# Expert FFN stage: index copies moved from the Pool to the Vector engine, and completion tracking of the accumulating row scatters reworked

A Trainium2 kernel in raw Bass, reviewed for correctness before it was run.

## The reference

~~~python
import numpy as np
import jax
import jax.numpy as jnp
def _softmax(x, axis=-1):
    return jax.nn.softmax(x, axis=axis)
def _gelu(x):
    return jax.nn.gelu(x, approximate=True)
def _silu(x):
    return jax.nn.silu(x)
def _sigmoid(x):
    return jax.nn.sigmoid(x)
def _layernorm(x, axis=-1, eps=1e-05):
    m = jnp.mean(x, axis=axis, keepdims=True)
    v = jnp.var(x, axis=axis, keepdims=True)
    return (x - m) / jnp.sqrt(v + eps)
def _scatter_add(tgt, idx, src, axis=0):
    return tgt.at[idx].add(src)
def _segment_sum(src, seg, n):
    return jax.ops.segment_sum(src, seg, n)
kernel_name = 'mk_gnn_ffn_d1_gnn_r8_941657'
def setup_inputs(seed: int=0):
    np.random.seed(seed)
    _w = jnp.asarray
    def _rec_inputs():
        import jax
        import jax.numpy as jnp
        _gk = jax.random.key(seed)
        x = -8.776e-05 + 1 * jax.random.normal(jax.random.fold_in(_gk, 1), (6250, 256), jnp.float32)
        _s = jax.random.randint(jax.random.fold_in(_gk, 2), (100000,), 0, 6250, jnp.int32)
        _d = jax.random.randint(jax.random.fold_in(_gk, 3), (100000,), 0, 6250, jnp.int32)
        _loop = jnp.arange(6250, dtype=jnp.int32)
        src = jnp.concatenate([_s, _d, _loop])
        dst = jnp.concatenate([_d, _s, _loop])
        _o = jnp.argsort(dst, stable=True)
        src = src[_o]
        dst = dst[_o]
        edge_type_32 = jax.random.randint(jax.random.fold_in(_gk, 12), (206250,), 0, 32, jnp.int32)
        edge_weight1 = jax.random.uniform(jax.random.fold_in(_gk, 13), (206250, 1), jnp.float32, 0.0, 0.999998)
        return (x, src, dst, edge_type_32, edge_weight1)
    x, src, dst, edge_type_32, edge_weight1 = _rec_inputs()
    def _L0_gnn_setup():
        import jax, jax.numpy as jnp
        import numpy as np
        N_NODES = 2500
        N_EDGES = 40000
        IN_DIM = 256
        OUT_DIM = 256
        NUM_RELS = 32
        NUM_BASES = 8
        key = jax.random.key(seed)
        k1, k2, k3, k4, k5, k6, k7 = jax.random.split(key, 7)
        h = jax.random.normal(k1, (N_NODES, IN_DIM), dtype=jnp.float32)
        src = jax.random.randint(k2, (N_EDGES,), 0, N_NODES, dtype=jnp.int32)
        dst = jax.random.randint(k3, (N_EDGES,), 0, N_NODES, dtype=jnp.int32)
        rel_type = jax.random.randint(k4, (N_EDGES,), 0, NUM_RELS, dtype=jnp.int32)
        norm = jax.random.uniform(k5, (N_EDGES, 1), dtype=jnp.float32)
        scale_w = np.sqrt(2.0) * np.sqrt(6.0 / (IN_DIM + OUT_DIM))
        bases = jax.random.uniform(k6, (NUM_BASES, IN_DIM, OUT_DIM), dtype=jnp.float32, minval=-scale_w, maxval=scale_w)
        scale_c = np.sqrt(2.0) * np.sqrt(6.0 / (NUM_RELS + NUM_BASES))
        w_comp = jax.random.uniform(k7, (NUM_RELS, NUM_BASES), dtype=jnp.float32, minval=-scale_c, maxval=scale_c)
        return {'h': h, 'src': src, 'dst': dst, 'rel_type': rel_type, 'norm': norm, 'bases': bases, 'w_comp': w_comp}
    _L0_gnn_all = _L0_gnn_setup()
    _L0_gnn_in = {k: v for k, v in _L0_gnn_all.items() if k in ('bases', 'w_comp')}
    del _L0_gnn_all
    def _L0_ffn_setup():
        import jax, jax.numpy as jnp
        import numpy as np
        B, S, D, E, H, K = (4, 512, 256, 8, 512, 2)
        key = jax.random.key(seed)
        ks = jax.random.split(key, 6)
        x = jax.random.normal(ks[0], (B, S, D), jnp.float32)
        Wg = jax.random.normal(ks[1], (D, E), jnp.float32) * 0.02
        bg = jnp.zeros((E,), jnp.float32)
        W1 = jax.random.normal(ks[2], (E, D, H), jnp.float32) * 0.02
        b1 = jnp.zeros((E, H), jnp.float32)
        W2 = jax.random.normal(ks[3], (E, H, D), jnp.float32) * 0.02
        b2 = jnp.zeros((E, D), jnp.float32)
        return {'x': x, 'Wg': Wg, 'bg': bg, 'W1': W1, 'b1': b1, 'W2': W2, 'b2': b2}
    _L0_ffn_all = _L0_ffn_setup()
    _L0_ffn_in = {k: v for k, v in _L0_ffn_all.items() if k in ('Wg', 'bg', 'W1', 'b1', 'W2', 'b2')}
    del _L0_ffn_all
    return {'x': x, 'src': src, 'dst': dst, 'edge_type_32': edge_type_32, 'edge_weight1': edge_weight1, 'L0_gnn_bases': _L0_gnn_in['bases'], 'L0_gnn_w_comp': _L0_gnn_in['w_comp'], 'L0_ffn_Wg': _L0_ffn_in['Wg'], 'L0_ffn_bg': _L0_ffn_in['bg'], 'L0_ffn_W1': _L0_ffn_in['W1'], 'L0_ffn_b1': _L0_ffn_in['b1'], 'L0_ffn_W2': _L0_ffn_in['W2'], 'L0_ffn_b2': _L0_ffn_in['b2']}
def reference(x, src, dst, edge_type_32, edge_weight1, L0_gnn_bases, L0_gnn_w_comp, L0_ffn_Wg, L0_ffn_bg, L0_ffn_W1, L0_ffn_b1, L0_ffn_W2, L0_ffn_b2):
    import jax
    import jax.numpy as jnp
    def _L0_gnn_ref(h, src, dst, rel_type, norm, bases, w_comp):
        import jax, jax.numpy as jnp
        import numpy as np
        N_NODES = 2500
        N_EDGES = 40000
        IN_DIM = 256
        OUT_DIM = 256
        NUM_RELS = 32
        NUM_BASES = 8
        weight = jnp.einsum('rb,bio->rio', w_comp, bases)
        xw = jnp.einsum('ni,rio->nro', h, weight)
        msg = xw[src, rel_type] * norm
        out = jax.ops.segment_sum(msg, dst, num_segments=h.shape[0])
        return jax.nn.relu(out)
    def _L0_ffn_ref(x, Wg, bg, W1, b1, W2, b2):
        import jax, jax.numpy as jnp
        import numpy as np
        B, S, D, E, H, K = (4, 512, 256, 8, 512, 2)
        Bv, Sv, Dv = x.shape
        gate_scores = x @ Wg + bg
        _, idx = jax.lax.top_k(gate_scores, K)
        mask = jax.nn.one_hot(idx, E, dtype=x.dtype).sum(axis=-2)
        xf = x.reshape(-1, Dv)
        mf = mask.reshape(-1, E)
        h = jax.nn.gelu(jnp.einsum('td,edh->teh', xf, W1) + b1[None], approximate=False)
        y = jnp.einsum('teh,ehd->ted', h, W2) + b2[None]
        out = jnp.einsum('ted,te->td', y, mf)
        return out.reshape(Bv, Sv, Dv)
    x = x + _L0_gnn_ref(_layernorm(x, axis=-1), src, dst, edge_type_32, edge_weight1, L0_gnn_bases, L0_gnn_w_comp)
    x = x + _L0_ffn_ref(_layernorm(x, axis=-1)[None], L0_ffn_Wg, L0_ffn_bg, L0_ffn_W1, L0_ffn_b1, L0_ffn_W2, L0_ffn_b2)[0]
    return x
_drawn_inputs = setup_inputs
def setup_inputs(seed=0):
    import zlib
    import numpy as np
    out = dict(_drawn_inputs(seed))
    spreads = {'L0_ffn_bg': (0.0, 0.275), 'L0_ffn_b1': (0.0, 0.721), 'L0_ffn_b2': (0.0, 0.1)}
    factors = {}
    for name, (base, spread) in spreads.items():
        noise = np.random.default_rng([zlib.crc32(name.encode()), seed]).standard_normal(out[name].shape)
        drawn = base * np.exp(spread * noise) if base else spread * noise
        out[name] = jnp.asarray(drawn.astype(out[name].dtype))
    for name, factor in factors.items():
        out[name] = (out[name] * factor).astype(out[name].dtype)
    return out
~~~

## The kernel before

This version passed the check below.

Parts that the change does not touch are left out, as marked.

~~~python
from contextlib import ExitStack
import concourse.bass as bass
from concourse import mybir
P = 128
ALU = mybir.AluOpType
AX = mybir.AxisListType
ACT = mybir.ActivationFunctionType
F32 = mybir.dt.float32
I32 = mybir.dt.int32
U32 = mybir.dt.uint32
U16 = mybir.dt.uint16
BF16 = mybir.dt.bfloat16
EPS = 1e-5
WIN = 16
RING = 16
STEP = 6
CODE = 2048
ROUND = 1.5 * (1 << 23)
LAG = 4
SKIP = 1 << 24
def wait_apart(eng, sem, value, passed_by):
    value = value if isinstance(value, int) else eng.to_reg(value)
# ... lines 23 to 40 left out
def gnn_moe_layer(nc, x, src, dst, etype, eweight, bases, w_comp, Wg, bg, W1, b1, W2, b2, out):
    N, D = x.shape
    E = src.shape[0]
    B = bases.shape[0]
    R = w_comp.shape[0]
    NE, _, H = W1.shape
    NT = -(-N // P)
    LAST = N - (NT - 1) * P
    BPT = P // WIN
    NBLK = NT * BPT
    EPAIR = 2 * P
    NPAIR = -(-E // EPAIR)
    NTILE = 2 * NPAIR
    NB1 = NBLK + 2
    JC = NBLK // 4
    QMAX = NBLK + (NTILE + NBLK) // STEP + 1
    NCOL = -(-NTILE // P)
    DH = D // P
    HC = H // P
    CG = 4
    NCG = NCOL // CG
    MS = P // 4
    REST_MG = -(-(NTILE - NCG * CG * P) // 16)
    COEFS = NCG * MS // 4 + REST_MG
    XC = 7
    HOUT = 16 * (-(-N // (XC * P)) + 1)
    GP = 2 * P
    PER_E = -(-N // GP) * 2
    NSLOT = NE * PER_E
    NGROUP = (2 * N + NE * (GP - 1)) // GP + NE
# ... lines 71 to 73 left out
    h_dram = nc.dram_tensor("h_scratch", (N, D), F32, kind="Internal").ap()
    xn_dram = nc.dram_tensor("xn_scratch", (N, D), F32, kind="Internal").ap()
    with ExitStack() as ctx:
        def sb(name, shape, dt=F32):
            return ctx.enter_context(nc.sbuf_tensor(name, shape, dt))
        def sem(name):
            return ctx.enter_context(nc.semaphore(name))
        psum = ctx.enter_context(nc.psum_tensor("psum", [P, 8, 512], F32))
# ... lines 82 to 96 left out
        EARLY = (WT0 - RING0) // (2 * D)
        assert RING0 + RING * 2 * D <= NE * DH * H + NE * HC * D
        coef = sb("coef", [P, (NTILE + STEP) * B])
        RAW = NCOL * P
# ... lines 101 to 103 left out
        BELOW0 = 5 * RAW + NCOL * NB1 // 2
        below = coef[0:JC, BELOW0:BELOW0 + 4 * NB1].rearrange("p (c j) -> p c j", j=NB1)
        assert BELOW0 + 4 * NB1 <= NTILE * B
        used = [0]
# ... lines 108 to 112 left out
        xb, xbT, hid, y_sb = late(2 * D), late(DH * GP), late(HC * GP), late(2 * D)
        slot_f = late(2 * NSLOT).rearrange("p (o c) -> p o c", o=2)
        slot_i = late(2 * NSLOT).bitcast(I32).rearrange("p (o c) -> p o c", o=2)
        group_e = late(3 * (NGROUP + 2) * NE).rearrange("p (o g e) -> p o g e", o=3, e=NE)
        cum_e = late(3 * NE * NE).rearrange("p (o f e) -> p o f e", o=3, e=NE)
# ... lines 118 to 120 left out
        S = sb("S", [P, 2 * STEP, P])
# ... lines 122 to 125 left out
        SPREAD = (P + 12) * R
# ... lines 127 to 179 left out
        slot_oh = sb("slot_oh", [P, 2, P])
        col_id = sb("col_id", [P, 2, NSLOT])
        token = sb("token", [P, 2])
        groups = sb("groups", [P, 5, NE])
        groups_i = sb("groups_i", [P, NE], I32)
        group_f = sb("group_f", [1, NGROUP + 2])
        group_col = sb("group_col", [1, NGROUP + 2], I32)
        group_end = sb("group_end", [1, NE], I32)
        gidx = sb("gidx", [P, 2], I32)
        sidx = sb("sidx", [P, 2], I32)
        pads = sem("pads")
        raw_in = [sem(f"raw_in{k}") for k in range(4)]
# ... lines 192 to 198 left out
        var_ok, std_ok, rs_ok = sem("var_ok"), sem("std_ok"), sem("rs_ok")
        norm_ok = sem("norm_ok")
        h_out = sem("h_out")
        passed_ok, first_ok = sem("passed_ok"), sem("first_ok")
        below_ok, Q_ok, last_ok, free_ps = sem("below_ok"), sem("Q_ok"), sem("last_ok"), sem("free_ps")
        tables = sem("tables")
        types_ok = sem("types_ok")
        spread_ok = sem("spread_ok")
        bc_ok = sem("bc_ok")
        oh_ok = sem("oh_ok")
        oh_used = sem("oh_used")
        sums_ok = sem("sums_ok")
        coef_ok = sem("coef_ok")
        w_in, b_in = sem("w_in"), sem("b_in")
        idx_ok = sem("idx_ok")
        ring_in = [sem(f"ring_in{k}") for k in range(RING)]
        gathered = sem("gathered")
        released = sem("released")
        S_ok = [sem(f"S_ok{k}") for k in range(STEP // 2)]
        S_used = [sem(f"S_used{k}") for k in range(STEP // 2)]
        blk_ok = sem("blk_ok")
        acc_zero = sem("acc_zero")
        tr_ok, aggT_ok = sem("tr_ok"), sem("aggT_ok")
        xf_ok = sem("xf_ok")
        xt_in, x1_ok, x1_out = sem("xt_in"), sem("x1_ok"), sem("x1_out")
        var2_ok, sd_ok, xn_ok, xn_out = sem("var2_ok"), sem("sd_ok"), sem("xn_ok"), sem("xn_out")
        xnT_ps, xnT_ok, gate_ps = sem("xnT_ps"), sem("xnT_ok"), sem("gate_ps")
        pick_ok, rank_ps, oh2_ok, map_ok = sem("pick_ok"), sem("rank_ps"), sem("oh2_ok"), sem("map_ok")
        dve_own, pool_own = sem("dve_own"), sem("pool_own")
        slots_ok = sem("slots_ok")
        g_idx_ok, s_idx_ok = sem("g_idx_ok"), sem("s_idx_ok")
        xb_in = [sem("xb_in0"), sem("xb_in1")]
        b1_ps, b1_ok = sem("b1_ps"), sem("b1_ok")
        xbT_ps, xbT_ok = sem("xbT_ps"), sem("xbT_ok")
        hid_ps, hid_ok = sem("hid_ps"), sem("hid_ok")
        y_ps, y_ok = sem("y_ps"), sem("y_ok")
        y_out = sem("y_out")
        block = ctx.enter_context(nc.Block())
        e_full = (E // (P * P)) * P * P
        e_rows = (E - e_full) // P
        e_rest = E - e_full - e_rows * P
        lists = [src, dst, eweight.rearrange("e o -> (e o)"), etype]
        raw_to = [raw_i[0], raw_i[1], raw_f[2], types_raw]
        raw_fl = [raw_f[0], raw_f[1], raw_f[2]]
        batches = [(k, c, min(4, NCOL - c)) for k in range(3) for c in range(0, NCOL, 4)]
        def entries(eng, i):
            def load(table, n, high):
                _, values = nc.values_load_multi_w_load_instructions(
                    table[0:1, bass.ds(i * 16, n)], engines=[eng.engine], min_val=0, max_val=high,
                    skip_runtime_bounds_check_because="uint16 that count steps and tiles")
                return values
            done, begin = load(steps_tab, BPT + 2, QMAX), load(begin_tab, BPT, CODE - 1)
            return [(done[jj], done[jj + 1], done[jj + 2], begin[jj]) for jj in range(BPT)]
        def tile_of(eng, step, begin):
            return nc.s_assert_within(eng.snap((step * STEP + begin) % CODE), 0, NTILE - 1,
                                      skip_runtime_bounds_check_because="the last step begins at a tile that exists")
        def last_group(eng, e):
            end = nc.values_load(group_end[0:1, e:e + 1], engines=[eng.engine], min_val=0, max_val=NGROUP,
                                 skip_runtime_bounds_check_because="it counts groups that exist")
            return eng.snap(end & (CODE - 1))
        def steps_of_tile(r):
            return LAST if isinstance(r, int) and r == NT - 1 else P
        @block.sync
        def _(sp):
            sp.wait_ge(pads, 5)
            for k in range(4):
                to = raw_to[k].rearrange("p (c e) -> p c e", e=P)
                c = e_full // (P * P)
                sp.dma_start(to[:, 0:c, :], lists[k][0:e_full].rearrange("(c p e) -> p c e", p=P, e=P)
                             ).then_inc(raw_in[k], 16)
                sp.dma_start(to[0:e_rows, c, :], lists[k][e_full:E - e_rest].rearrange("(p e) -> p e", e=P)
                             ).then_inc(raw_in[k], 16)
                sp.dma_start(to[e_rows:e_rows + 1, c, 0:e_rest],
                             lists[k][E - e_rest:E].rearrange("(o e) -> o e", o=1)).then_inc(raw_in[k], 16)
            for n in range(NT // XC - 1):
# ... lines 274 to 290 left out
            def relay(slot, turn, m, lagged):
                sp.wait_ge(ring_in[slot], turn * 32 + 32)
                sp.sem_inc(gathered, 2)
                if lagged:
                    at = sp.value_load(free_at[0:1, bass.ds(m - LAG, 1)], min_val=1, max_val=QMAX + 1)
                    sp.wait_ge(S_used[-1], at)
                    sp.sem_inc(released, 1)
            sp.wait_ge(tables, 6)
            for m in range(RING):
# ... lines 300 to 303 left out
            for k in range(NPAIR % RING):
                relay(k, NPAIR // RING, NPAIR // RING * RING + k, True)
            sp.sem_inc(gathered, STEP)
        @block.gpsimd
        def _(pool):
# ... lines 309 to 318 left out
            g.iota(nodes[:, :], [[1, NBLK * WIN]], base=0, channel_multiplier=0).then_inc(consts, 1)
            g.iota(part[:, 0:1], [[0, 1]], base=0, channel_multiplier=1).then_inc(consts, 1)
            pool.wait_ge(pool_own, 1)
            g.affine_select(out=ident[:, :], in_=ones[:, :], compare_op=ALU.is_equal, fill=0.0, base=0,
                            pattern=[[-1, P]], channel_multiplier=1).then_inc(consts, 1)
            g.affine_select(out=lower[:, :], in_=ones[:, :], compare_op=ALU.is_gt, fill=0.0, base=0,
                            pattern=[[1, P]], channel_multiplier=-1).then_inc(consts, 1)
            pool.wait_ge(batch_out, len([0 for k, _, _ in batches if k == 0]))
            pool.wait_ge(h_out, HOUT)
            turns = NPAIR // (2 * RING)
            def indices(half, m0, n):
                g.tensor_copy(idx[:, half, 0:2 * n], srcT[:, bass.ds(m0 * 2, 2 * n)]).then_inc(idx_ok, 1)
            def gathers(half, m0, n, copies, after, first=False):
                wait_apart(pool, idx_ok, copies + 1, (h_out, HOUT))
                for k in range(n):
                    if first and k == EARLY:
                        pool.wait_ge(coef_ok, COEFS)
                    if not first:
                        wait_apart(pool, released, m0 + (k - RING + 1), (h_out, HOUT))
                    if k == RING - 1:
                        indices(1 - half, m0 + RING, after)
                    for t in range(2):
                        at = (k * 2 + t) * D
                        g.indirect_dma_start(
                            out=ring[:, at:at + D], out_offset=None, in_=h_dram,
                            in_offset=bass.IndirectOffsetOnAxis(ap=idx[:, half, 2 * k + t:2 * k + t + 1], axis=0)
                        ).then_inc(ring_in[k], 16)
            rest = NPAIR - turns * 2 * RING
            assert 0 < rest <= RING
            indices(0, 0, RING)
            gathers(0, 0, RING, 0, RING, first=True)
            gathers(1, RING, RING, 1, RING)
            with pool.Fori(1, turns) as turn:
                gathers(0, turn * 2 * RING, RING, turn * 2, RING)
                gathers(1, turn * 2 * RING + RING, RING, turn * 2 + 1, RING)
            gathers(0, turns * 2 * RING, rest, turns * 2, 0)
            pool.wait_ge(slots_ok, 1)
            pool.wait_ge(xn_out, 16 * NT + 16)
            pool.wait_ge(x1_out, 16 * NT + 16)
            def add_rows(h, rows):
                g.indirect_dma_start(
                    out=out, out_offset=bass.IndirectOffsetOnAxis(ap=sidx[:, h:h + 1], axis=0), in_=rows,
                    in_offset=None, bounds_check=N - 1, oob_is_err=False, compute_op=ALU.add).then_inc(y_out, 16)
            def slots(to, which, k, done, ready, after=None):
                c = nc.values_load(group_col[0:1, bass.ds(k, 1)], engines=[pool.engine], min_val=0,
                                   max_val=NSLOT - 2,
                                   skip_runtime_bounds_check_because="it is held below the last column")
                if after:
                    pool.wait_ge(*after)
                g.tensor_copy(to[:, :], slot_i[:, which, bass.ds(c, 2)]).then_inc(done, 1)
                wait_apart(pool, done, ready, (slots_ok, 1))
            def fetch(k, after=None):
                slots(gidx, 0, k, g_idx_ok, k + 1, after)
                for h in range(2):
                    g.indirect_dma_start(
                        out=xb[:, h * D:(h + 1) * D], out_offset=None, in_=xn_dram,
                        in_offset=bass.IndirectOffsetOnAxis(ap=gidx[:, h:h + 1], axis=0)).then_inc(xb_in[h], 16)
            fetch(0)
            g.memset(sidx[:, :], SKIP).then_inc(s_idx_ok, 1)
            pool.wait_ge(s_idx_ok, 1)
            for h in range(2):
                add_rows(h, zeros[:, :])
                pool.wait_ge(y_out, 16 * h + 16)
            fetch(1, (xbT_ps, 1))
            with pool.Fori(0, last_group(pool, NE - 1)) as k:
                fetch(k + 2, (xbT_ps, k + 2))
                slots(sidx, 1, k, s_idx_ok, k + 2, (y_out, k * 32 + 32))
                for h in range(2):
                    wait_apart(pool, y_ok, k * 2 + (3 + h), (slots_ok, 1))
                    if h:
                        wait_apart(pool, y_out, k * 32 + 48, (slots_ok, 1))
                    add_rows(h, y_sb[:, h * D:(h + 1) * D])
            end = last_group(pool, NE - 1)
            pool.wait_ge(y_out, end * 32 + 32)
            for h in range(2):
                pool.wait_ge(xb_in[h], end * 16 + 32)
        @block.tensor
        def _(pe):
            t = nc.tensor
            pe.wait_ge(consts, 7)
            for n, (k, c, w) in enumerate(batches):
                if c == 0:
                    if k < 2:
                        pe.wait_ge(conv, k + 1)
                    else:
                        pe.wait_ge(raw_in[2], 48)
                if n >= 8:
                    pe.wait_ge(batch_out, n - 7)
                for u in range(w):
                    mm = t.transpose(bank[n % 8][:, u * P:(u + 1) * P],
                                     raw_fl[k][:, (c + u) * P:(c + u + 1) * P], ident[:, :])
                mm.then_inc(batch, 1)
            pe.wait_ge(passed_ok, NCOL + 1)
            pe.wait_ge(batch_out, len(batches))
            for c in range(NCOL):
                t.matmul(bank[4][:, 0:NB1], ones16[:, :], passed[:, c, :], start=(c == 0), stop=(c == NCOL - 1))
            for n in range(8):
                k, nxt = n % 4, n // 4
                for c in range(NCOL):
                    mm = t.matmul(bank[5][0:JC, n:n + 1], passed[:, c, k * JC + nxt:(k + 1) * JC + nxt],
                                  ones16[:, 0:1], start=(c == 0), stop=(c == NCOL - 1))
            mm.then_inc(first_ok, 1)
            pe.wait_ge(below_ok, 4)
            for k in range(4):
                mm = t.matmul(bank[6][:, 0:NB1], ones[0:JC, :], below[:, k, :], start=(k == 0), stop=(k == 3))
            mm.then_inc(Q_ok, 1)
            pe.wait_ge(last_ok, 1)
            for c in range(NCOL):
                mm = t.matmul(bank[c // 4][0:1, c % 4 * P:(c % 4 + 1) * P], last_step[:, c:c + 1], ident[:, :],
                              start=True, stop=True)
            mm.then_inc(free_ps, 1)
            pe.wait_ge(types_ok, 3)
            pe.sem_inc(oh_used, 4)
            spread_ps = [bank[0], bank[1], bank[2], bank[7]]
            def spread_types(g, m):
                t.matmul(spread_ps[m], spread[:, bass.ds((g // NCG * 4 + m) * P, P)],
                         types[:, bass.ds(g % NCG * (CG * P), CG * P)], start=True, stop=True).then_inc(spread_ok, 1)
            def comps(to, buf, c):
                return t.matmul(to, onehot[buf][:, c * P:(c + 1) * P],
                                comp_parts[:, :, :].rearrange("p k n -> p (k n)"), start=True, stop=True)
            GROUPS = NCG * MS // 4
# ... lines 440 to 455 left out
            def spread_rest(i):
                for m in range(4):
                    mm = t.matmul(bank[7][:, m * P:(m + 1) * P], spread[:, bass.ds((i * 4 + m) * P, P)],
                                  types[:, NCG * CG * P:], start=True, stop=True)
                mm.then_inc(spread_ok, 1)
# ... lines 461 to 472 left out
            pe.wait_ge(tables, 6)
            def steps(j, jj, start, end, begin):
                wait_apart(pe, acc_zero, j + 1, (tables, 6))
                with pe.Fori(start, end) as g:
                    first = tile_of(pe, g, begin)
                    pe.wait_ge(gathered, first + STEP)
                    for u in range(STEP):
                        if u % 2 == 0:
                            pe.wait_ge(S_ok[u // 2], g + 1)
                        mm = t.matmul(acc[jj % 2][:, 0:D], S[:, jj % 2 * STEP + u, :],
                                      ring[:, bass.ds((first + u) % (2 * RING) * D, D)],
                                      start=False, stop=False, skip_group_check=True)
                        if u % 2 == 1:
                            mm.then_inc(S_used[u // 2], 1)
# ... lines 487 to 512 left out
            def route_work(jj, r):
# ... lines 514 to 519 left out
                if jj == 7:
                    k = steps_of_tile(r)
                    pe.wait_ge(oh2_ok, r + 1)
                    for c in range(2):
                        mm = t.matmul(ps_slot[:, 0:NSLOT], slot_oh[0:k, c, :], col_id[0:k, c, :],
                                      start=False, stop=False, skip_group_check=True)
                    mm.then_inc(map_ok, 1)
            def tile(i, first):
                blocks = entries(pe, i)
                for jj in range(BPT):
# ... lines 530 to 537 left out
                    if not (isinstance(i, int) and i < 2):
                        route_work(jj, i - 2)
            pe.sem_inc(map_ok, 1)
            tile(0, True)
            pe.wait_ge(bases_in, 16)
            tile(1, False)
            with pe.Fori(2, NT) as i:
                tile(i, False)
            turn_block(NBLK - 1, 1)
            route_work(2, NT - 2)
# ... lines 548 to 553 left out
            pe.wait_ge(acc_zero, NBLK + 2)
            pe.sem_inc(y_ps, 2)
            pe.wait_ge(b_in, 32)
            t.transpose(ps_y[1][:, 0:NE * HC], b1_rows[0:NE * HC, :], ident[0:NE * HC, 0:NE * HC]).then_inc(b1_ps, 1)
            pe.wait_ge(slots_ok, 1)
            pe.wait_ge(w_in, 32)
            def rows_T(k):
                for h in range(2):
                    pe.wait_ge(xb_in[h], k * 16 + 16)
                for n in range(2 * DH):
                    h, half = n // 2, n % 2
                    mm = t.transpose(ps_xT[:, n * P:(n + 1) * P], xb[:, half * D + h * P:half * D + (h + 1) * P],
                                     ident[:, :])
                mm.then_inc(xbT_ps, 1)
            def up(k, e):
                pe.wait_ge(xbT_ok, k + 1)
# ... lines 570 to 575 left out
            def down(k, e):
                for half in range(2):
                    pe.wait_ge(y_ok, k * 2 + (1 + half))
                    for c in range(HC):
                        if half == 0:
# ... lines 581 to 596 left out
        def _(act_):
            a = nc.scalar
            act_.wait_ge(consts, 7)
            for n, (k, c, w) in enumerate(batches):
                act_.wait_ge(batch, n + 1)
                to = (srcT, dstT, wT)[k][:, c * P:(c + w) * P]
                a.activation(to, bank[n % 8][:, 0:w * P], ACT.Copy).then_inc(batch_out, 1)
            for n in range(NT // XC):
                part_of = slice(n * XC, (n + 1) * XC)
# ... lines 606 to 613 left out
            GROUPS = NCG * MS // 4
# ... lines 615 to 634 left out
            act_.wait_ge(tables, 6)
            def block_out(j, jj, end):
                act_.wait_ge(S_used[-1], end + 1)
                if not (isinstance(j, int) and j < 2):
                    act_.wait_ge(tr_ok, j - 1)
# ... lines 640 to 649 left out
            def norm_work(jj, r):
                k = steps_of_tile(r)
                rows = bass.ds(r * P, k)
                if jj == 0:
                    act_.wait_ge(x1_ok, r + 1)
                    act_.dma_start(xt[0:k, :], x[rows, :]).then_inc(xt_in, 16)
                if jj == 2:
                    act_.wait_ge(x1_ok, r + 2)
                    act_.dma_start(out[rows, :], x1[0:k, :]).then_inc(x1_out, 16)
                if jj == 3:
                    act_.wait_ge(var2_ok, r + 1)
                    a.activation(brs[:, 0:1], bmv[:, 1:2], ACT.Sqrt, bias=eps[:, 0:1]).then_inc(sd_ok, 1)
                if jj == 5:
                    act_.wait_ge(xn_ok, r + 1)
                    act_.dma_start(xn_dram[rows, :], xn[0:k, :]).then_inc(xn_out, 16)
                    act_.wait_ge(xnT_ps, r + 1)
                    a.activation(xnT[:, :], ps_small[:, 0:D], ACT.Copy).then_inc(xnT_ok, 1)
# ... lines 667 to 694 left out
            act_.wait_ge(b1_ok, 1)
            act_.wait_ge(slots_ok, 1)
            def rows_out(k):
                act_.wait_ge(xbT_ps, k + 1)
                a.activation(xbT, ps_xT[:, 0:DH * GP], ACT.Copy).then_inc(xbT_ok, 1)
            rows_out(0)
            start = 0
            for e in range(NE):
                end = last_group(act_, e)
                with act_.Fori(start, end) as k:
                    act_.wait_ge(y_ps, k * 2 + 2)
                    for c in range(HC):
                        wait_apart(act_, hid_ps, k * HC + (c + 1), (slots_ok, 1))
                        a.activation(hid[:, c * GP:(c + 1) * GP], ps_h[c][:, 0:GP],
                                     ACT.Gelu, bias=b1T[:, e * HC + c:e * HC + c + 1]).then_inc(hid_ok, 1)
# ... lines 710 to 712 left out
        def _(dve):
# ... lines 714 to 758 left out
            for c in range(NCOL):
                v.tensor_scalar(passed[:, c, :], nodes[:, 0:NB1], end_b[:, c:c + 1], None, ALU.is_gt
                                ).then_inc(passed_ok, 1)
            def whole_steps(to, x, rows, cols):
                q, over, qi = div_f[0:rows, 1, 0:cols], div_f[0:rows, 2, 0:cols], div_i[0:rows, 0:cols]
                own.mark(v.tensor_scalar(q, x, 0.5, 1.0 / STEP, ALU.add, ALU.mult))
# ... lines 765 to 818 left out
            whole_steps(last_step[:, :], div_f[:, 0, :], P, NCOL)
            v.tensor_scalar(last_step[:, :], last_step[:, :], 2.0, None, ALU.add).then_inc(last_ok, 1)
            for n in range(4, NT // XC):
                statistics(n)
# ... lines 823 to 846 left out
            def type_onehot(s, m, used):
                dve.wait_ge(bc_ok, s + 2)
                dve.wait_ge(oh_used, used + 1)
                v.tensor_scalar(onehot[m], spread_sb[m], partf[:, 0:1], None, ALU.is_equal).then_inc(oh_ok, 1)
            def sum_parts(done, g, products, n):
                dve.wait_ge(oh_used, done)
                if not (isinstance(g, int) and g == 0):
                    dve.wait_ge(coef_ok, g)
# ... lines 855 to 860 left out
            GROUPS = NCG * MS // 4
# ... lines 862 to 882 left out
            with dve.Fori(0, REST_MG) as i:
                dve.wait_ge(bc_ok, i + (GROUPS * 4 + 3))
                dve.wait_ge(oh_used, i + (GROUPS * 4 + 4))
                v.tensor_scalar(onehot[1], spread_sb[1], partf[:, 0:1], None, ALU.is_equal).then_inc(oh_ok, 1)
                at = NCG * CG * P
                sum_parts(i + (GROUPS * 4 + 5), i + GROUPS, products[:, 0:4, :, :], P)
                coefficients(i + GROUPS,
                             coef[:, bass.ds(i * (16 * B) + at * B, 16 * B)].rearrange(
                                 "p (c t b) -> p c t b", c=1, b=B),
                             wT[:, bass.ds(i * 16 + at, 16)].rearrange("p (c t o) -> p c t o", c=1, o=1),
                             [P, 1, 16, B], P)
            dve.wait_ge(coef_ok, COEFS)
            own.mark(v.memset(coef[:, NTILE * B:], 0.0))
            own.mark(v.memset(ps_slot[:, :], 0.0))
            own.mark(v.tensor_scalar(count[:, :], nodes[:, 0:NE], float(PER_E * P), None, ALU.mult))
            own.mark(v.tensor_copy(token[:, 0:1], part[:, 0:1]))
            dve.wait_ge(small_in, 96)
            dve.wait_ge(coef_ok, COEFS)
            own.settle()
            def build(j, jj, before, start, end, begin):
                window = nodes[:, bass.ds(j * WIN, WIN)].rearrange("p (o n) -> p o n", o=1).to_broadcast([P, B, WIN])
                with dve.Fori(start, end) as g:
                    first = tile_of(dve, g, begin)
                    done = dve.snap((g > start) * g + (g <= start) * before + 1)
                    for u in range(STEP):
                        if u % 2 == 0:
                            dve.wait_ge(S_used[u // 2], done)
                        c = coef[:, bass.ds((first + u) * B, B)].rearrange("p (b o) -> p b o", o=1)
                        op = v.scalar_tensor_tensor(
                            S[:, jj % 2 * STEP + u, :].rearrange("p (b n) -> p b n", n=WIN), window,
                            dstT[:, bass.ds(first + u, 1)], c.to_broadcast([P, B, WIN]),
                            ALU.is_equal, ALU.mult)
                        if u % 2 == 1:
                            op.then_inc(S_ok[u // 2], 1)
            def norm_work(jj, r):
                if jj == 2:
                    dve.wait_ge(xf_ok, r + 1)
                    dve.wait_ge(xt_in, r * 16 + 16)
                    dve.wait_ge(x1_out, r * 16 + 16)
                    v.scalar_tensor_tensor(x1[:, :], ps_node[:, 0:D], 0.0, xt[:, :], ALU.max, ALU.add
                                           ).then_inc(x1_ok, 1)
# ... lines 924 to 928 left out
                if jj == 4:
                    dve.wait_ge(sd_ok, r + 1)
                    own.mark(v.reciprocal(brs[:, 1:2], brs[:, 0:1]))
                    own.settle()
                    dve.wait_ge(xn_out, r * 16 + 16)
                    v.tensor_scalar(xn[:, :], x1[:, :], bmv[:, 0:1], brs[:, 1:2], ALU.subtract, ALU.mult
                                    ).then_inc(xn_ok, 1)
# ... lines 936 to 940 left out
            def route_work(jj, r):
# ... lines 942 to 951 left out
                if jj == 3:
# ... lines 953 to 955 left out
                    own.mark(v.tensor_tensor(count[:, :], ps_small[:, 288:288 + NE], count[:, :], ALU.add))
                    to = place[:, :].rearrange("p (o e) -> p o e", o=1).to_broadcast([P, 2, NE])
                    own.mark(v.tensor_tensor(picked[:, :, :], to, pick[:, 0:2, :], ALU.mult))
                if jj == 4:
                    own.settle()
# ... lines 961 to 963 left out
                if jj == 5:
                    own.settle()
                    own.mark(v.tensor_scalar(slot[:, 2, :], slot[:, 1, :], ROUND, None, ALU.add))
                    own.mark(v.tensor_scalar(token[:, 1:2], token[:, 0:1], 1.0, None, ALU.add))
                    own.settle()
                    own.mark(v.tensor_scalar(slot[:, 3, :], slot[:, 2, :], -ROUND, -float(P), ALU.add, ALU.mult))
                    own.mark(v.tensor_scalar(token[:, 0:1], token[:, 0:1], float(P), None, ALU.add))
                    dve.wait_ge(map_ok, r + 1)
                    own.mark(v.tensor_scalar(col_id[:, 0, :], nodes[:, 0:NSLOT], ROUND, slot[:, 2, 0:1],
                                             ALU.add, ALU.is_equal))
                    own.settle()
                    own.mark(v.tensor_tensor(slot[:, 4, :], slot[:, 3, :], slot[:, 0, :], ALU.add))
                if jj == 6:
                    own.settle()
                    own.mark(v.tensor_scalar(col_id[:, 1, :], nodes[:, 0:NSLOT], ROUND, slot[:, 2, 1:2],
                                             ALU.add, ALU.is_equal))
                    for c in range(2):
                        own.mark(v.tensor_scalar(slot_oh[:, c, :], nodes[:, 0:P], slot[:, 4, c:c + 1], token[:, 1:2],
                                                 ALU.is_equal, ALU.mult))
                    own.settle()
                    dve.sem_inc(oh2_ok, 1)
            MARKS = 20
            def tile(i, first):
# ... lines 987 to 994 left out
            dve.wait_ge(tables, 6)
            dve.sem_inc(x1_ok, 1)
            tile(0, True)
            tile(1, False)
            with dve.Fori(2, NT) as i:
                own.enter(i - 2, MARKS)
                tile(i, False)
                own.leave(NT - 2)
            for jj in range(BPT):
# ... lines 1004 to 1008 left out
            dve.wait_ge(map_ok, NT + 1)
            own.mark(v.tensor_scalar(slot_f[:, 0, :], ps_slot[:, 0:NSLOT], -1.0, 0.0, ALU.add, ALU.max))
            own.mark(v.tensor_scalar(slot_f[:, 1, :], ps_slot[:, 0:NSLOT], 0.0, float(SKIP), ALU.is_equal, ALU.mult))
            own.mark(v.scalar_tensor_tensor(groups[:, 0, :], nodes[:, 0:NE], -float(PER_E * P), count[:, :],
                                            ALU.mult, ALU.add))
            ids = nodes[:, 0:NE]
            by_row = ids.rearrange("p (f o) -> p f o", o=1).to_broadcast([P, NE, NE])
            by_col = ids.rearrange("p (o e) -> p o e", o=1).to_broadcast([P, NE, NE])
            own.mark(v.tensor_tensor(cum_e[:, 0, :, :], by_row, by_col, ALU.is_ge))
            own.settle()
            own.mark(v.tensor_copy(slot_i[:, 0, :], slot_f[:, 0, :]))
            own.mark(v.tensor_tensor(slot_i[:, 1, :], slot_f[:, 0, :], slot_f[:, 1, :], ALU.add))
            own.mark(v.tensor_scalar(groups[:, 1, :], groups[:, 0, :], float(GP - 1), None, ALU.add))
            own.settle()
            own.mark(v.tensor_copy(groups_i[:, :], groups[:, 1, :]))
            own.settle()
            own.mark(v.tensor_scalar(groups_i[:, :], groups_i[:, :], 8, None, ALU.arith_shift_right))
            own.settle()
            own.mark(v.tensor_scalar(groups[:, 2, :], groups_i[:, :], 1.0, None, ALU.max))
            own.settle()
            n_of = groups[:, 2, :].rearrange("p (o e) -> p o e", o=1).to_broadcast([P, NE, NE])
            own.mark(v.tensor_tensor(cum_e[:, 1, :, :], cum_e[:, 0, :, :], n_of, ALU.mult))
            own.mark(v.tensor_scalar(groups[:, 4, :], groups[:, 2, :], -2.0, float(PER_E), ALU.mult, ALU.add))
            own.settle()
            own.mark(v.tensor_reduce(groups[:, 3, :], cum_e[:, 1, :, :], AX.X, ALU.add))
            own.settle()
            own.mark(v.tensor_copy(group_end[:, :], groups[0:1, 3, :]))
            G = NGROUP + 2
            number = nodes[0:1, 0:G].rearrange("p (g o) -> p g o", o=1).to_broadcast([1, G, NE])
            ends = groups[0:1, 3, :].rearrange("p (o e) -> p o e", o=1).to_broadcast([1, G, NE])
            rests = groups[0:1, 4, :].rearrange("p (o e) -> p o e", o=1).to_broadcast([1, G, NE])
            own.mark(v.tensor_tensor(group_e[0:1, 0, :, :], number, ends, ALU.is_ge))
            own.settle()
            own.mark(v.tensor_tensor(group_e[0:1, 1, :, :], group_e[0:1, 0, :, :], rests, ALU.mult))
            own.settle()
            own.mark(v.tensor_reduce(group_f[:, :], group_e[0:1, 1, :, :], AX.X, ALU.add))
            own.settle()
            own.mark(v.scalar_tensor_tensor(group_f[:, :], nodes[0:1, 0:G], 2.0, group_f[:, :], ALU.mult, ALU.add))
            own.settle()
            v.tensor_scalar(group_col[:, :], group_f[:, :], float(NSLOT - 2), None, ALU.min).then_inc(slots_ok, 1)
            dve.wait_ge(slots_ok, 1)
            dve.wait_ge(b_in, 32)
            start = 0
            dve.sem_inc(y_ok, 2)
            for e in range(NE):
                end = last_group(dve, e)
                with dve.Fori(start, end) as k:
                    for h in range(2):
                        wait_apart(dve, y_ps, k * 2 + (3 + h), (slots_ok, 1))
                        wait_apart(dve, y_out, k * 32 + (16 + 16 * h), (slots_ok, 1))
                        v.tensor_tensor(y_sb[:, h * D:(h + 1) * D], ps_y[h][:, 0:D],
                                        b2_bc[:, e * D:(e + 1) * D], ALU.add).then_inc(y_ok, 1)
                start = end
_INS = ['x', 'src', 'dst', 'edge_type_32', 'edge_weight1', 'L0_gnn_bases', 'L0_gnn_w_comp', 'L0_ffn_Wg',
        'L0_ffn_bg', 'L0_ffn_W1', 'L0_ffn_b1', 'L0_ffn_W2', 'L0_ffn_b2']
def kernel(**inputs):
    import numpy as _np
    import concourse.bacc as _bacc
    from concourse.bass_utils import run_bass_kernel_spmd as _run
    nc = _bacc.Bacc("TRN2", target_bir_lowering=False, num_devices=1)
    arrays, args = {}, []
    for name in _INS:
        a = _np.ascontiguousarray(inputs[name])
        arrays[f"in_{name}"] = a
        args.append(nc.dram_tensor(f"in_{name}", a.shape, mybir.dt.from_np(a.dtype), kind="ExternalInput").ap())
    out = nc.dram_tensor("out_rows", inputs["x"].shape, F32, kind="ExternalOutput").ap()
    gnn_moe_layer(nc, *args, out)
    r = _run(nc, [arrays], core_ids=[0])
    return r.results[0]["out_rows"]
~~~

## The change

The change takes the per-group index copies off the Pool queue: the Vector engine now fills `gidx` and `sidx` from `slot_i`, and the Pool only issues gathers and scatters. The scatter semaphore is split into one per half, so the two accumulating scatters of a group can overlap. The priming scatters, whose rows are all skipped, move ahead of the waits for the routing tables, so that their latency is hidden.

~~~diff
--- before.py
+++ after.py
@@ -231,9 +231,10 @@
         b1_ps, b1_ok = sem("b1_ps"), sem("b1_ok")
         xbT_ps, xbT_ok = sem("xbT_ps"), sem("xbT_ok")
         hid_ps, hid_ok = sem("hid_ps"), sem("hid_ok")
         y_ps, y_ok = sem("y_ps"), sem("y_ok")
-        y_out = sem("y_out")
+        y_out = [sem("y_out0"), sem("y_out1")]
+        skip_ok = sem("skip_ok")
         block = ctx.enter_context(nc.Block())
         e_full = (E // (P * P)) * P * P
         e_rows = (E - e_full) // P
         e_rest = E - e_full - e_rows * P
@@ -351,47 +352,39 @@
             with pool.Fori(1, turns) as turn:
                 gathers(0, turn * 2 * RING, RING, turn * 2, RING)
                 gathers(1, turn * 2 * RING + RING, RING, turn * 2 + 1, RING)
             gathers(0, turns * 2 * RING, rest, turns * 2, 0)
-            pool.wait_ge(slots_ok, 1)
-            pool.wait_ge(xn_out, 16 * NT + 16)
-            pool.wait_ge(x1_out, 16 * NT + 16)
             def add_rows(h, rows):
                 g.indirect_dma_start(
-                    out=out, out_offset=bass.IndirectOffsetOnAxis(ap=sidx[:, h:h + 1], axis=0), in_=rows,
-                    in_offset=None, bounds_check=N - 1, oob_is_err=False, compute_op=ALU.add).then_inc(y_out, 16)
-            def slots(to, which, k, done, ready, after=None):
-                c = nc.values_load(group_col[0:1, bass.ds(k, 1)], engines=[pool.engine], min_val=0,
-                                   max_val=NSLOT - 2,
-                                   skip_runtime_bounds_check_because="it is held below the last column")
-                if after:
-                    pool.wait_ge(*after)
-                g.tensor_copy(to[:, :], slot_i[:, which, bass.ds(c, 2)]).then_inc(done, 1)
-                wait_apart(pool, done, ready, (slots_ok, 1))
-            def fetch(k, after=None):
-                slots(gidx, 0, k, g_idx_ok, k + 1, after)
+                    out=out, out_offset=bass.IndirectOffsetOnAxis(ap=sidx[:, h:h + 1], axis=0),
+                    in_=rows, in_offset=None, bounds_check=N - 1, oob_is_err=False,
+                    compute_op=ALU.add).then_inc(y_out[h], 16)
+            def fetch(k):
+                wait_apart(pool, g_idx_ok, k + 1, (slots_ok, 1))
                 for h in range(2):
                     g.indirect_dma_start(
                         out=xb[:, h * D:(h + 1) * D], out_offset=None, in_=xn_dram,
                         in_offset=bass.IndirectOffsetOnAxis(ap=gidx[:, h:h + 1], axis=0)).then_inc(xb_in[h], 16)
-            fetch(0)
-            g.memset(sidx[:, :], SKIP).then_inc(s_idx_ok, 1)
-            pool.wait_ge(s_idx_ok, 1)
+            g.memset(sidx[:, :], SKIP).then_inc(skip_ok, 1)
+            pool.wait_ge(skip_ok, 1)
             for h in range(2):
                 add_rows(h, zeros[:, :])
-                pool.wait_ge(y_out, 16 * h + 16)
-            fetch(1, (xbT_ps, 1))
+            pool.wait_ge(slots_ok, 1)
+            pool.wait_ge(xn_out, 16 * NT + 16)
+            pool.wait_ge(x1_out, 16 * NT + 16)
+            fetch(0)
+            pool.wait_ge(xbT_ps, 1)
+            fetch(1)
             with pool.Fori(0, last_group(pool, NE - 1)) as k:
-                fetch(k + 2, (xbT_ps, k + 2))
-                slots(sidx, 1, k, s_idx_ok, k + 2, (y_out, k * 32 + 32))
+                wait_apart(pool, xbT_ps, k + 2, (slots_ok, 1))
+                fetch(k + 2)
+                wait_apart(pool, s_idx_ok, k + 1, (slots_ok, 1))
                 for h in range(2):
                     wait_apart(pool, y_ok, k * 2 + (3 + h), (slots_ok, 1))
-                    if h:
-                        wait_apart(pool, y_out, k * 32 + 48, (slots_ok, 1))
                     add_rows(h, y_sb[:, h * D:(h + 1) * D])
             end = last_group(pool, NE - 1)
-            pool.wait_ge(y_out, end * 32 + 32)
             for h in range(2):
+                pool.wait_ge(y_out[h], end * 16 + 16)
                 pool.wait_ge(xb_in[h], end * 16 + 32)
         @block.tensor
         def _(pe):
             t = nc.tensor
@@ -1047,16 +1040,30 @@
             own.settle()
             v.tensor_scalar(group_col[:, :], group_f[:, :], float(NSLOT - 2), None, ALU.min).then_inc(slots_ok, 1)
             dve.wait_ge(slots_ok, 1)
             dve.wait_ge(b_in, 32)
+            def indices(to, which, k, done):
+                c = nc.values_load(group_col[0:1, bass.ds(k, 1)], engines=[dve.engine], min_val=0,
+                                   max_val=NSLOT - 2,
+                                   skip_runtime_bounds_check_because="it is held below the last column")
+                v.tensor_copy(to[:, :], slot_i[:, which, bass.ds(c, 2)]).then_inc(done, 1)
+            dve.sem_inc(y_ok, 2)
+            indices(gidx, 0, 0, g_idx_ok)
+            for h in range(2):
+                dve.wait_ge(xb_in[h], 16)
+            indices(gidx, 0, 1, g_idx_ok)
             start = 0
-            dve.sem_inc(y_ok, 2)
             for e in range(NE):
                 end = last_group(dve, e)
                 with dve.Fori(start, end) as k:
                     for h in range(2):
+                        wait_apart(dve, xb_in[h], k * 16 + 32, (slots_ok, 1))
+                    indices(gidx, 0, k + 2, g_idx_ok)
+                    for h in range(2):
+                        wait_apart(dve, y_out[h], k * 16 + 16, (slots_ok, 1))
+                    indices(sidx, 1, k, s_idx_ok)
+                    for h in range(2):
                         wait_apart(dve, y_ps, k * 2 + (3 + h), (slots_ok, 1))
-                        wait_apart(dve, y_out, k * 32 + (16 + 16 * h), (slots_ok, 1))
                         v.tensor_tensor(y_sb[:, h * D:(h + 1) * D], ps_y[h][:, 0:D],
                                         b2_bc[:, e * D:(e + 1) * D], ALU.add).then_inc(y_ok, 1)
                 start = end
 _INS = ['x', 'src', 'dst', 'edge_type_32', 'edge_weight1', 'L0_gnn_bases', 'L0_gnn_w_comp', 'L0_ffn_Wg',
~~~

## The check

The check is the build for the chip, then a run in the instruction-level simulator with its race detector on. The run must end, and the outputs must be finite and agree with the reference within bounds. The ways it can end:

A. it passes
B. a data race: two accesses to the same memory (SBUF, PSUM or DRAM) that nothing orders, a PSUM bank conflict among them
C. a semaphore race: a wait that different increments can meet, or an increment or clear that is not ordered with a wait and can change what the wait sees
D. deadlock or hang: instructions wait on each other for ever, whether the build finds the cycle, the simulator stops, or the run times out
E. NaN or inf turns up in an output or on the way
F. wrong values: finite, but they differ from the reference by more than the check allows
G. a read of memory that was never written or still holds another tile's data, or an access out of bounds
H. the build refuses the kernel: no space, an operand or instruction that the hardware rules do not allow, or a check of the builder such as low-precision accumulation
I. the chip stops the program with an error

## The review, before the run

**Gather indices, `gidx`.** The Vector engine writes them and the Pool's gathers read them. `fetch(k)` waits for `g_idx_ok` at k+1. The increments are 1, 2, then k+3 in trip k, which is what `fetch(k + 2)` needs. Trip k overwrites `gidx` only after `xb_in[h]` reaches k*16+32, when fetch k+1 has landed. Safe.

**Gather target, `xb`.** The Pool waits for `xbT_ps` at 1 before `fetch(1)` and at k+2 before `fetch(k + 2)`. The PE has then transposed the previous group. Safe.

**Scatter indices, `sidx`.** The memset is followed by `skip_ok`, the skip scatters, `y_out[h]` at 16, and then the Vector copy. Later copies wait for `y_out[h]` at k*16+16 on both halves. `s_idx_ok` now has only Vector increments, and k+1 matches them. Safe.

**`y_sb`.** Both halves of group k-1 have completed before the Vector engine writes either half. The Pool waits for `y_ok` at k*2+3+h. Safe.

**Final counts.** There are end+2 fetches, giving end*16+32, and end+1 scatters per half, giving end*16+16. Both closing waits match.

**Semaphore ambiguity.** Each of `xb_in[h]` and `y_out[h]` has one DMA in flight. The next one needs `g_idx_ok` or `s_idx_ok`, which the Vector engine gives only after its own wait. Safe.

**Deadlock.** Vector trip k needs fetch k+1, which the Pool issued in trip k-1 (or before the loop for k=0). It also needs scatter k-1, likewise from Pool trip k-1, or the skip scatters for k=0. Pool trip k needs `rows_T(k+1)` and Vector trip k. The Vector prologue needs only `fetch(0)`, so no cycle appears.

**Numerics.** The int32 copy on the Vector engine would keep its values even if it passed through fp32. Its values are tokens below 6250 or exactly 1<<24, so it is exact. Slots beyond a group's fill hold SKIP and are dropped by `bounds_check=N - 1`.

**`zeros`.** Its definition is not shown. The Pool has passed `batch_out`, `h_out` and `coef_ok` before the skip scatters, so an early constant would be ordered.

**DRAM `out`: least trust.** Before the change, every access to `out` was in one chain. The Pool waited for `x1_out` at 16*NT+16 before any scatter, and it waited on `y_out` between the two halves. Two of those orderings are gone.

1. `add_rows(h, zeros[:, :])` now precedes `pool.wait_ge(x1_out, 16 * NT + 16)`. The Pool gets there once its last gathers are issued, when up to RING pairs are still unconsumed. ACT still has `act_.dma_start(out[rows, :], x1[0:k, :])` to issue for the last tiles. Nothing orders those writes with the skip scatters, whose destination operand is all of `out`.
2. In the loop, the wait on `y_out` at k*32+48 between the halves is deleted. The scatters for h=0 and h=1 are both read-modify-write on `out` and are in flight together. The two skip scatters overlap each other in the same way.

The Trainium skill's DMA page says that two DMAs through one engine are not ordered by the queue, and that only the completion semaphore orders them. Sharing the Pool queue therefore does not help.

By value this is harmless. All skip rows are out of bounds. The two halves of a group belong to one expert, and a token occurs once per expert, so their rows are disjoint. Groups k and k+1 can share a token, but both `y_out` waits before `s_idx_ok` order them.

The result depends on whether the race detector resolves indirect rows or takes the declared operand, the whole of `out`. No line of code shows the rows to be disjoint, because the index data alone decides it. The old code used separate semaphores for `xb_in` but a serial chain for these scatters, which suggests that the ordering was needed.

Chances: A 0.42, B 0.47, C 0.03, D 0.03, E 0.01, F 0.01, G 0.01, H 0.02, I 0.00.

Forecast: B

## The result

The version passed the check. It also gave the right result on a Trainium2 chip.

## Why

The riskiest memory is `out`, which three kinds of writer name as their destination: the row stores, the skip scatters and the real scatters.

**Skip scatters.** `add_rows(h, zeros[:, :])` now runs before `pool.wait_ge(x1_out, 16 * NT + 16)`, so stores such as `act_.dma_start(out[rows, :], x1[0:k, :])` may still be pending. All entries of `sidx` are then `SKIP`, which is `1 << 24`, and `bounds_check=N - 1, oob_is_err=False` drops them (N is 6250). No row of `out` is read or written, so on those bytes nothing needs an order. A fill value below N would have let the read-modify-write cross a store and lose data. `sidx` is an `sb(...)` tensor of its own, and `fetch(0)`, which fills the late buffer `xb`, still stands behind `slots_ok`.

**Two halves of one group.** These scatters may now be in flight together. Each group lies within one expert's columns. `top_k` picks two different experts, so a token appears at most once per expert. Unfilled slots carry `SKIP`. The rows of the two halves are therefore disjoint.

**Two groups.** A token can appear in groups of two experts. In trip k the Vector engine runs `wait_apart(dve, y_out[h], k * 16 + 16, (slots_ok, 1))` for both halves before `indices(sidx, 1, k, s_idx_ok)`. The Pool waits for `s_idx_ok` at k+1 before it scatters group k, so group k-1 has landed whole. Waiting for `y_out[0]` only would have let an addend be lost. All real scatters also still follow the `x1_out` wait.

**Counts.** The memset's increment goes to `skip_ok`, so `s_idx_ok` reaches k+1 only through k+1 Vector copies. Had it stayed on `s_idx_ok`, the wait at 1 would have passed on the memset alone. Each half has its own `y_out` semaphore and never more than one DMA in flight on it: one skip scatter plus one per trip gives the closing `end * 16 + 16`. With one semaphore for both overlapping halves, their increments would have mixed.

**`gidx`.** Two copies precede the loop and trip k makes copy k+3, which `fetch(k + 2)` waits for. The wait on `xb_in[h]` at `k * 16 + 32` shows that fetch k+1 has finished with the old indices. The highest k+2 is end+1, at most NGROUP+1, inside the `NGROUP + 2` entries of `group_col`.

**`y_sb`.** Before trip k writes it, both halves of group k-1 have completed. The Pool then waits for `y_ok` at `k * 2 + (3 + h)` per half.

**Progress.** The Vector prologue needs only `fetch(0)`, and the Pool issues it without waiting for the Vector loop. In trip k the Vector engine needs fetch k+1 and scatter k-1, and the Pool issues both before it waits for `s_idx_ok` at k+1.

**Numerics.** Copying int32 on the Vector engine, even if it went through fp32, would be exact for tokens below 6250 and for `1 << 24`, a power of two.

The evidence does not settle how the race detector treats indirect rows. The pass shows only that it reported neither overlap on `out`. It may have resolved the rows, or it may not compare such pairs. The bodies of `wait_apart` and of much of the PE loop are left out, so progress there rests on the pass.

## On a chip

A simulator pass leaves open whether overlapping accumulating scatters interleave differently on the chip; the Trainium skill's DMA page says that such accumulates can lose an update when they touch the same bytes. Here the rows are disjoint or skipped by the code's index rules, and the chip run gave the right result, though it shows only the timing of that run.

## The review in hindsight

The review forecast B and the version passed. It had already shown that all skip rows are out of bounds, that the two halves' rows are disjoint, and that the `y_out` waits order different groups. That closed the danger to the values.

It then rested the forecast on the race detector: "No line of code shows the rows to be disjoint, because the index data alone decides it." It named both ways the detector could treat indirect rows and leaned, 0.47 to 0.42, to the whole declared operand, which nothing printed supports. `bounds_check=N - 1` with a `sidx` full of `SKIP` settles the bytes of the skip scatters in code, and the one-expert-per-group layout, with a token at most once per expert, settles those of the halves.

The further step "which suggests that the ordering was needed" was also weak. The old version had one `y_out` for both halves, waited on at separate counts such as `k * 32 + 48`. With a shared count, overlap would make those waits ambiguous, so the chain had another use. The change replaces that semaphore with one per half, which removes this use. The checks of the index buffers, counts and numerics were right.

## What to carry to other kernels

When a wait between two DMAs is removed, ask what it protected: the bytes, the meaning of a shared semaphore count, or both. If it was the count alone, one semaphore per in-flight DMA may replace it. For indirect accumulating scatters, work out which rows can really meet, skipped rows included, and check that a scatter and any other access that can share a row, a plain store included, still have a completion wait between them.
